# Filler matmuls on the Tensor engine during the idle gaps of the attention phase

A Trainium2 kernel in raw Bass, reviewed for correctness before it was run.

## The reference

~~~python
import numpy as np
import jax
import jax.numpy as jnp
def _softmax(x, axis=-1):
    return jax.nn.softmax(x, axis=axis)
def _gelu(x):
    return jax.nn.gelu(x, approximate=True)
def _silu(x):
    return jax.nn.silu(x)
def _sigmoid(x):
    return jax.nn.sigmoid(x)
def _layernorm(x, axis=-1, eps=1e-05):
    m = jnp.mean(x, axis=axis, keepdims=True)
    v = jnp.var(x, axis=axis, keepdims=True)
    return (x - m) / jnp.sqrt(v + eps)
def _scatter_add(tgt, idx, src, axis=0):
    return tgt.at[idx].add(src)
def _segment_sum(src, seg, n):
    return jax.ops.segment_sum(src, seg, n)
kernel_name = 'mk_macaron_d2_jaxref_r8_bb349e'
def setup_inputs(seed: int=0):
    np.random.seed(seed)
    _w = jnp.asarray
    def _L0_attn_setup():
        import jax, jax.numpy as jnp
        import numpy as np
        import math
        IN_DIM = 128
        LATENT_DIM = 32
        OUT_DIM = 128
        def _kaiming(key, fan_out, fan_in):
            std = math.sqrt(2.0 / fan_in)
            return jax.random.normal(key, (fan_out, fan_in), dtype=jnp.float32) * std
        key = jax.random.key(seed)
        kx, kt, kp, kg = jax.random.split(key, 4)
        x = jax.random.normal(kx, (8, 512, IN_DIM), dtype=jnp.float32)
        W_theta = _kaiming(kt, LATENT_DIM, IN_DIM)
        W_phi = _kaiming(kp, LATENT_DIM, IN_DIM)
        W_g = _kaiming(kg, OUT_DIM, IN_DIM)
        return {'x': x, 'W_theta': W_theta, 'W_phi': W_phi, 'W_g': W_g}
    _L0_attn_in = _L0_attn_setup()
    def _L0_ffn_setup():
        import jax, jax.numpy as jnp
        import numpy as np
        D_IN, D_HID = (128, 512)
        def _ternary(key, shape):
            return jax.random.randint(key, shape, -1, 2).astype(jnp.float32)
        def _tlin(x, w, s):
            return jnp.einsum('bsi,oi->bso', x, w) * s
        key = jax.random.key(seed)
        ks = jax.random.split(key, 12)
        inv = lambda fan: 1.0 / np.sqrt(fan).astype(np.float32)
        return {'x': jax.random.normal(ks[0], (4, 256, D_IN), dtype=jnp.float32), 'w1_w': _ternary(ks[1], (D_HID, D_IN)), 'w1_s': jax.random.uniform(ks[2], (D_HID,), dtype=jnp.float32) * inv(D_IN), 'w2_w': _ternary(ks[3], (D_HID, D_IN)), 'w2_s': jax.random.uniform(ks[4], (D_HID,), dtype=jnp.float32) * inv(D_IN), 'h1_w': _ternary(ks[5], (D_HID, D_HID)), 'h1_s': jax.random.uniform(ks[6], (D_HID,), dtype=jnp.float32) * inv(D_HID), 'h2_w': _ternary(ks[7], (D_HID, D_HID)), 'h2_s': jax.random.uniform(ks[8], (D_HID,), dtype=jnp.float32) * inv(D_HID), 'w3_w': _ternary(ks[9], (D_IN, D_HID)), 'w3_s': jax.random.uniform(ks[10], (D_IN,), dtype=jnp.float32) * inv(D_HID)}
    _L0_ffn_in = _L0_ffn_setup()
    def _L1_attn_setup():
        import jax, jax.numpy as jnp
        import numpy as np
        NUM_HEADS = 16
        THETA = 10000.0
        def _rope(x, theta):
            S, d_k = (x.shape[1], x.shape[-1])
            k = jnp.arange(d_k // 2, dtype=jnp.float32)
            inv_freq = theta ** (-2.0 * k / d_k)
            ang = jnp.arange(S, dtype=jnp.float32)[:, None] * inv_freq
            cos = jnp.cos(ang)[None, :, None, :]
            sin = jnp.sin(ang)[None, :, None, :]
            x_even = x[..., 0::2]
            x_odd = x[..., 1::2]
            y_even = cos * x_even - sin * x_odd
            y_odd = sin * x_even + cos * x_odd
            y = jnp.stack([y_even, y_odd], axis=-1)
            return y.reshape(x.shape)
        key = jax.random.key(seed)
        ks = jax.random.split(key, 5)
        B, S, D = (2, 256, 128)
        std = 1.0 / np.sqrt(D)
        return {'in_features': jax.random.normal(ks[0], (B, S, D), dtype=jnp.float32), 'W_Q': jax.random.normal(ks[1], (D, D), dtype=jnp.float32) * std, 'W_K': jax.random.normal(ks[2], (D, D), dtype=jnp.float32) * std, 'W_V': jax.random.normal(ks[3], (D, D), dtype=jnp.float32) * std, 'W_O': jax.random.normal(ks[4], (D, D), dtype=jnp.float32) * std}
    _L1_attn_in = _L1_attn_setup()
    def _L1_ffn_setup():
        import jax, jax.numpy as jnp
        import numpy as np
        B, L, H = (8, 256, 128)
        E, K, R = (8, 2, 64)
        def _gates(cls_tok, Wr):
            logits = cls_tok @ Wr.T
            top_vals, top_idx = jax.lax.top_k(logits, K)
            neg_inf = jnp.full_like(logits, -jnp.inf)
            rows = jnp.arange(logits.shape[0])[:, None]
            masked = neg_inf.at[rows, top_idx].set(top_vals)
            return jax.nn.softmax(masked, axis=-1)
        key = jax.random.key(seed)
        k1, k2, k3, k4 = jax.random.split(key, 4)
        x = jax.random.normal(k1, (B, L, H), dtype=jnp.float32)
        Wr = jax.random.normal(k2, (E, H), dtype=jnp.float32) * (1.0 / np.sqrt(H))
        A = jax.random.normal(k3, (E, R, H), dtype=jnp.float32) * (1.0 / np.sqrt(H))
        Bw = jax.random.normal(k4, (E, H, R), dtype=jnp.float32) * (1.0 / np.sqrt(R))
        return {'x': x, 'Wr': Wr, 'A': A, 'Bw': Bw}
    _L1_ffn_in = _L1_ffn_setup()
    _d = {'L0_attn_x': _L0_attn_in['x'], 'L0_attn_W_theta': _L0_attn_in['W_theta'], 'L0_attn_W_phi': _L0_attn_in['W_phi'], 'L0_attn_W_g': _L0_attn_in['W_g'], 'L0_ffn_w1_w': _L0_ffn_in['w1_w'], 'L0_ffn_w1_s': _L0_ffn_in['w1_s'], 'L0_ffn_w2_w': _L0_ffn_in['w2_w'], 'L0_ffn_w2_s': _L0_ffn_in['w2_s'], 'L0_ffn_h1_w': _L0_ffn_in['h1_w'], 'L0_ffn_h1_s': _L0_ffn_in['h1_s'], 'L0_ffn_h2_w': _L0_ffn_in['h2_w'], 'L0_ffn_h2_s': _L0_ffn_in['h2_s'], 'L0_ffn_w3_w': _L0_ffn_in['w3_w'], 'L0_ffn_w3_s': _L0_ffn_in['w3_s'], 'L1_attn_W_Q': _L1_attn_in['W_Q'], 'L1_attn_W_K': _L1_attn_in['W_K'], 'L1_attn_W_V': _L1_attn_in['W_V'], 'L1_attn_W_O': _L1_attn_in['W_O'], 'L1_ffn_Wr': _L1_ffn_in['Wr'], 'L1_ffn_A': _L1_ffn_in['A'], 'L1_ffn_Bw': _L1_ffn_in['Bw']}
    _x0 = _d['L0_attn_x']
    _d['L0_attn_x'] = jax.random.normal(jax.random.fold_in(jax.random.key(seed), 1), (16, 256, 128), dtype=_x0.dtype)
    del _x0
    return _d
def reference(L0_attn_x, L0_attn_W_theta, L0_attn_W_phi, L0_attn_W_g, L0_ffn_w1_w, L0_ffn_w1_s, L0_ffn_w2_w, L0_ffn_w2_s, L0_ffn_h1_w, L0_ffn_h1_s, L0_ffn_h2_w, L0_ffn_h2_s, L0_ffn_w3_w, L0_ffn_w3_s, L1_attn_W_Q, L1_attn_W_K, L1_attn_W_V, L1_attn_W_O, L1_ffn_Wr, L1_ffn_A, L1_ffn_Bw):
    def _L0_attn_ref(x, W_theta, W_phi, W_g):
        import jax, jax.numpy as jnp
        import numpy as np
        import math
        IN_DIM = 128
        LATENT_DIM = 32
        OUT_DIM = 128
        def _kaiming(key, fan_out, fan_in):
            std = math.sqrt(2.0 / fan_in)
            return jax.random.normal(key, (fan_out, fan_in), dtype=jnp.float32) * std
        theta_x = jnp.einsum('bnf,lf->bnl', x, W_theta)
        phi_x = jnp.einsum('bnf,lf->bnl', x, W_phi)
        fun_g_x = jnp.einsum('bnf,of->bno', x, W_g)
        scale = 1.0 / math.sqrt(IN_DIM)
        att = jnp.einsum('bnl,bml->bnm', theta_x, phi_x) * scale
        return jnp.einsum('bnm,bmo->bno', att, fun_g_x)
    def _L0_ffn_ref(x, w1_w, w1_s, w2_w, w2_s, h1_w, h1_s, h2_w, h2_s, w3_w, w3_s):
        import jax, jax.numpy as jnp
        import numpy as np
        D_IN, D_HID = (128, 512)
        def _ternary(key, shape):
            return jax.random.randint(key, shape, -1, 2).astype(jnp.float32)
        def _tlin(x, w, s):
            return jnp.einsum('bsi,oi->bso', x, w) * s
        h = jax.nn.silu(_tlin(x, w1_w, w1_s)) * _tlin(x, w2_w, w2_s)
        h = jax.nn.gelu(_tlin(h, h1_w, h1_s), approximate=False)
        h = jax.nn.gelu(_tlin(h, h2_w, h2_s), approximate=False)
        return _tlin(h, w3_w, w3_s)
    def _L1_attn_ref(in_features, W_Q, W_K, W_V, W_O):
        import jax, jax.numpy as jnp
        import numpy as np
        NUM_HEADS = 16
        THETA = 10000.0
        def _rope(x, theta):
            S, d_k = (x.shape[1], x.shape[-1])
            k = jnp.arange(d_k // 2, dtype=jnp.float32)
            inv_freq = theta ** (-2.0 * k / d_k)
            ang = jnp.arange(S, dtype=jnp.float32)[:, None] * inv_freq
            cos = jnp.cos(ang)[None, :, None, :]
            sin = jnp.sin(ang)[None, :, None, :]
            x_even = x[..., 0::2]
            x_odd = x[..., 1::2]
            y_even = cos * x_even - sin * x_odd
            y_odd = sin * x_even + cos * x_odd
            y = jnp.stack([y_even, y_odd], axis=-1)
            return y.reshape(x.shape)
        B, S, D = in_features.shape
        H = NUM_HEADS
        d_k = D // H
        scale = 1.0 / np.sqrt(np.float32(d_k))
        q = jnp.einsum('kd,bsd->bsk', W_Q, in_features).reshape(B, S, H, d_k)
        k = jnp.einsum('kd,bsd->bsk', W_K, in_features).reshape(B, S, H, d_k)
        v = jnp.einsum('vd,bsd->bsv', W_V, in_features).reshape(B, S, H, d_k)
        q = _rope(q, THETA)
        k = _rope(k, THETA)
        q = q.transpose(0, 2, 1, 3)
        k = k.transpose(0, 2, 1, 3)
        v = v.transpose(0, 2, 1, 3)
        scores = jnp.einsum('bhqd,bhkd->bhqk', q, k) * scale
        causal = jnp.tril(jnp.ones((S, S), dtype=bool))
        scores = jnp.where(causal[None, None], scores, -jnp.inf)
        attn = jax.nn.softmax(scores, axis=-1)
        out = jnp.einsum('bhqk,bhkd->bhqd', attn, v)
        out = out.transpose(0, 2, 1, 3).reshape(B, S, D)
        return jnp.einsum('dv,bsv->bsd', W_O, out)
    def _L1_ffn_ref(x, Wr, A, Bw):
        import jax, jax.numpy as jnp
        import numpy as np
        B, L, H = (8, 256, 128)
        E, K, R = (8, 2, 64)
        def _gates(cls_tok, Wr):
            logits = cls_tok @ Wr.T
            top_vals, top_idx = jax.lax.top_k(logits, K)
            neg_inf = jnp.full_like(logits, -jnp.inf)
            rows = jnp.arange(logits.shape[0])[:, None]
            masked = neg_inf.at[rows, top_idx].set(top_vals)
            return jax.nn.softmax(masked, axis=-1)
        gates = _gates(x[:, 0, :], Wr)
        mid = jnp.einsum('blh,erh->belr', x, A)
        expert_out = jnp.einsum('belr,ehr->belh', mid, Bw)
        weighted = jnp.einsum('be,belh->blh', gates, expert_out)
        return x + weighted
    x = L0_attn_x
    x = x + 0.5 * _L0_ffn_ref(_layernorm(x, axis=-1), L0_ffn_w1_w, L0_ffn_w1_s, L0_ffn_w2_w, L0_ffn_w2_s, L0_ffn_h1_w, L0_ffn_h1_s, L0_ffn_h2_w, L0_ffn_h2_s, L0_ffn_w3_w, L0_ffn_w3_s)
    x = x + _L0_attn_ref(_layernorm(x, axis=-1), L0_attn_W_theta, L0_attn_W_phi, L0_attn_W_g)
    x = x + 0.5 * _L0_ffn_ref(_layernorm(x, axis=-1), L0_ffn_w1_w, L0_ffn_w1_s, L0_ffn_w2_w, L0_ffn_w2_s, L0_ffn_h1_w, L0_ffn_h1_s, L0_ffn_h2_w, L0_ffn_h2_s, L0_ffn_w3_w, L0_ffn_w3_s)
    x = x + 0.5 * _L1_ffn_ref(_layernorm(x, axis=-1), L1_ffn_Wr, L1_ffn_A, L1_ffn_Bw)
    x = x + _L1_attn_ref(_layernorm(x, axis=-1), L1_attn_W_Q, L1_attn_W_K, L1_attn_W_V, L1_attn_W_O)
    x = x + 0.5 * _L1_ffn_ref(_layernorm(x, axis=-1), L1_ffn_Wr, L1_ffn_A, L1_ffn_Bw)
    return x
_drawn_inputs = setup_inputs
def setup_inputs(seed=0):
    import zlib
    import numpy as np
    out = dict(_drawn_inputs(seed))
    spreads = {}
    factors = {}
    for name, (base, spread) in spreads.items():
        noise = np.random.default_rng([zlib.crc32(name.encode()), seed]).standard_normal(out[name].shape)
        drawn = base * np.exp(spread * noise) if base else spread * noise
        out[name] = jnp.asarray(drawn.astype(out[name].dtype))
    for name, factor in factors.items():
        out[name] = (out[name] * factor).astype(out[name].dtype)
    return out
~~~

## The kernel before

This version passed the check below.

Parts that the change does not touch are left out, as marked.

~~~python
from contextlib import ExitStack
from dataclasses import dataclass, field
import numpy as np
import concourse.bass as bass
from concourse import mybir
F32 = mybir.dt.float32
F32R = mybir.dt.float32r
BF16 = mybir.dt.bfloat16
ALU = mybir.AluOpType
ACT = mybir.ActivationFunctionType
AX = mybir.AxisListType.X
NB = 16
S = 256
D = 128
HID = 512
NC = 8
TC = 512
NH = 16
DHEAD = 8
EPS = 1e-5
NEG = -1.0e30
SCALE = float(1.0 / np.sqrt(np.float32(DHEAD)))
PARTS = [(0, 1024), (1024, 3072), (3072, 5632)]
@dataclass
class Step:
    name: str
    n: int
    c: int = 0
    j: int = 0
    h: int = 0
    u: int = 0
    g: int = 0
    s: int = 0
    kind: str = ""
    b: int = 0
    b2: int = 0
    i: int = 0
    x: int = 0
    emptied: list = field(default_factory=list)
    emptied2: list = field(default_factory=list)
    given: object = None
    src: object = None
    at: dict = field(default_factory=dict)
    done: float = 0.0
TAKES = {
    "weights": [("V", 2.0, 2.1)], "scan": [("A", 1.9, 2.0)], "second_parts": [("V", 0.6, 0.6)],
    "flag": [("P", 0.1, 0.2), ("V", 0.1, 0.15)], "mark": [("P", 0.1, 0.1)],
    "stat": [("V", 1.39, 1.48)], "power": [("G", 1.02, 1.03)], "scaled": [("V", 0.07, 0.15)],
    "norm": [("V", 0.51, 0.6), ("G", 1.54, 1.57)], "norm_a": [("A", 1.54, 1.65)],
    "xtf": [("P", 0.36, 0.6), ("A", 0.48, 0.59), ("V", 0.6, 0.69)], "xta": [("P", 0.36, 0.6), ("A", 0.48, 0.59)],
    "xtp": [("P", 0.36, 0.6), ("A", 0.48, 0.59)],
    "up": [("P", 0.92, 1.07)], "silu": [("A", 0.57, 0.68)], "mul": [("V", 0.66, 0.75)],
    "split": [("A", 0.49, 0.6), ("V", 0.6, 0.69)], "hid": [("P", 0.92, 1.07)], "gelu": [("A", 0.69, 0.66)],
    "down": [("P", 0.92, 1.07)], "y": [("A", 0.57, 0.67)], "back": [("P", 0.37, 0.6), ("V", 0.6, 0.68)],
    "theta": [("P", 0.98, 1.05), ("A", 0.48, 0.57)], "phi": [("P", 0.44, 0.71), ("A", 0.32, 0.43)],
    "pg": [("P", 0.99, 1.06), ("A", 0.26, 0.36)], "att0": [("P", 1.08, 1.15), ("V", 0.6, 0.68)],
    "table": [("P", 1.1, 1.3), ("V", 0.6, 0.68)], "logit": [("P", 0.37, 0.55), ("V", 0.85, 0.95)],
    "tanh": [("A", 0.09, 0.2)], "gate": [("V", 0.14, 0.23)], "pick": [("G", 2.75, 2.82)], "pick_b": [("G", 1.25, 1.3)],
    "expert": [("P", 0.42, 0.6), ("V", 0.33, 0.41)],
    "qk": [("P", 0.95, 1.02), ("V", 1.9, 2.05)], "turned": [("G", 1.23, 1.27)],
    "cast0": [("A", 0.52, 0.62), ("S", 0.95, 0.95), ("D", 2.5)], "rest0": [("G", 1.11, 1.16)],
    "cast1": [("A", 0.52, 0.62), ("S", 0.95, 0.95), ("D", 2.5)],
    "rest1": [("G", 1.12, 1.16), ("S", 0.95, 0.95), ("D", 2.3)], "reloc": [("S", 2.95, 2.95), ("D", 3.6)],
    "value": [("P", 0.83, 1.05), ("A", 0.48, 0.59)], "vexp": [("A", 0.31, 0.41)], "ones": [("G", 2.64, 2.7)],
    "pass1": [("P", 0.35, 0.51), ("V", 0.868, 0.95)], "peak": [("V", 0.88, 1.0)],
    "max_out": [("P", 0.22, 0.29), ("V", 0.2, 0.27), ("S", 1.18, 1.18), ("D", 3.2)],
    "pass2": [("P", 0.18, 0.34), ("A", 0.69, 0.81), ("G", 0.59, 0.63)],
    "weigh": [("P", 0.79, 0.86), ("A", 0.27, 0.38)], "ot_out": [("S", 0.45, 0.45), ("D", 6.6)],
    "vl_in": [("S", 1.12, 1.12), ("D", 3.7)], "recip": [("V", 1.66, 1.74)], "norm_out": [("G", 0.68, 0.72)],
    "proj": [("P", 0.64, 0.71), ("V", 0.33, 0.41)], "store": [("S", 0.9, 0.9)], "sel": [("S", 0.5, 0.5)],
    "spread": [("P", 3.6, 3.8), ("V", 2.15, 2.3)],
}
HOPS = {"P": 0.06, "V": 0.04, "A": 0.04, "G": 0.08, "S": 0.05}
BESIDE = ("norm",)
KINDS = {"up": "r", "hid": "r", "down": "r", "pass1": "h", "pass2": "h"}
TABLES = {"silu": "silu", "gelu": "gelu", "pass2": "exp"}
AHEAD = 0.0
KEPT = 4
QUEUED = 1.5
LEAD = 14
QUEUE = [(0, 0), (0, 1), (0, 2)] + [(p, c - 3 * p) for c in range(3, NC) for p in (0, 1)] + [(1, 5), (1, 6), (1, 7)]
class Ring:
    def __init__(self, ids):
        self.ids, self.i = list(ids), -1
        self.free = {k: [] for k in self.ids}
    def get(self, order):
        while True:
            for k in range(len(self.ids)):
                i = self.ids[(self.i + 1 + k) % len(self.ids)]
                free = self.free[i]
                if free is not None and order.left(free) <= order.clock["P"] + AHEAD:
                    self.i = self.ids.index(i)
                    self.free[i] = None
                    return i, free
            yield
class Order:
    def __init__(self):
        self.steps, self.count = [], {}
        self.clock = dict.fromkeys("PVAGS", 0.0)
        self.lnr = Ring(range(3))
        self.xtr = Ring(range(2))
        self.sr = Ring((6, 7))
        self.gr = Ring(range(3))
        self.l0r = Ring(range(1))
        self.moer = Ring(range(2))
        self.xpr = Ring(range(2))
        self.rope = Ring(range(1))
        self.yr = Ring(range(1))
        self.bank = [[] for _ in range(6)]
        self.jobs = []
        self.l0_done = set()
        self.queue = list(QUEUE)
        self.ups = 0
        self.last_down = {}
        self.dead = []
        self.first = None
        self.turn = {"prep": 0, "reloc": 0, "peaks": 0, "probs": 0}
        self.qfree = [None] * KEPT
        self.vfree = [None] * KEPT
        self.otfree = [[], []]
        self.vcfree = [[], []]
        self.hmfree = []
        self.pbfree = [[], [], [], []]
        self.outs = [0] * NC
        self.table = self.pe = ""
        self.lay()
    def put(self, name, **k):
        n = self.count.get(name, 0)
        self.count[name] = n + 1
        st = Step(name, n, **k)
        self.steps.append(st)
        src = list(st.src) if isinstance(st.src, (list, tuple)) else [st.src]
        if name in ("hid", "down"):
            src = src[st.x:st.x + 2]
        ready = max([s.at["A"] if s.name in ("cast0", "cast1") else s.done for s in src if s is not None]
                    + [self.left(st.emptied)])
        later = self.left(st.emptied2)
        t = ready
        for i, (eng, us, *way) in enumerate(TAKES[name]):
            if eng == "D":
                t += us
                continue
            if eng == "P":
                kind = KINDS.get(name, "f")
                self.clock["P"] += 0.08 * (kind != "h" and self.pe == "h")
                self.pe = kind
            if eng == "A":
                table = "gelu" if name == "tanh" and self.table == "silu" else TABLES.get(name, self.table)
                self.clock["A"] += 1.29 * (table != self.table)
                self.table = table
            if i or name == "up":
                t = max(t, later - 0.45 * (name == "up"))
            s0 = max((ready if name in BESIDE else t) + HOPS[eng], self.clock[eng])
            self.note(eng, s0, s0 + us, name)
            self.clock[eng] = s0 + us
            t = st.at[eng] = s0 + way[0]
        st.done = max([t] + [st.at[e] for e in st.at if name in BESIDE])
        return st
    def note(self, eng, a, z, name):
        pass
    def left(self, steps):
        return max([s.at["A"] if s.name == "pass2" else s.at["V"] - 0.25 if s.name == "logit" else s.done
                    for s in steps or []] + [0.0])
    def add(self, prio, job):
        self.jobs.append((prio, len(self.steps), job))
    def run(self):
        while self.jobs:
            n = len(self.steps)
            self.jobs.sort(key=lambda j: (j[0]() if callable(j[0]) else j[0], j[1]))
            for j in list(self.jobs):
                if next(j[2], "end") == "end":
                    self.jobs.remove(j)
                if len(self.steps) > n:
                    break
            else:
                self.clock["P"] += 0.1
                assert self.clock["P"] < 1e4, "no job can go on"
    def until(self, t):
        while self.clock["P"] + AHEAD < t:
            yield
    def single(self):
        while True:
            ok = [b for b in range(6) if self.bank[b] is not None and self.left(self.bank[b]) <= self.clock["P"] + AHEAD]
            if ok:
                b = min(ok, key=lambda b: self.left(self.bank[b]))
                free, self.bank[b] = self.bank[b], None
                return b, free
            yield
    def pair(self, eng):
        while True:
            for b in (4, 2, 0):
                if self.clock[eng] < self.clock["P"] + QUEUED and self.bank[b] is not None and self.bank[b + 1] is not None and self.left(self.bank[b] + self.bank[b + 1]) <= self.clock["P"] + AHEAD:
                    return b
            yield
    def layer_norm(self, kind, c, src):
        i, free = yield from self.lnr.get(self)
        st = self.put("stat", kind=kind, c=c, i=i, emptied=free, src=src)
        yield from self.until(st.done - 0.5)
        st = self.put("power", kind=kind, c=c, i=i, src=st)
        yield from self.until(st.done - 0.3)
        if kind == "n":
            st = self.put("scaled", c=c, i=i, src=st)
        nm = self.put("norm_a" if kind == "n" else "norm", kind=kind, c=c, i=i, src=st)
        yield from self.until(nm.done)
        return i, nm
    def feed(self, s, box):
        p, c = box["ffn"]
        while p and c not in self.l0_done:
            yield
        i, nm = yield from self.layer_norm("f", c, None)
        b, free = yield from self.sr.get(self)
        xt = self.put("xtf", c=c, s=s, i=i, b=b, emptied=free, src=nm)
        self.lnr.free[i] = [xt]
        self.sr.free[b] = [xt]
        box["xt"] = xt
    def next_feed(self, s):
        if not self.queue:
            return None
        box = {"ffn": self.queue.pop(0)}
        self.add(1, self.feed(s, box))
        return box
    def stream(self, s):
        box = self.next_feed(s)
        while box:
            p, c = box["ffn"]
            first = (p, c) == QUEUE[0]
            while "xt" not in box:
                yield
            xt = box["xt"]
            yield from self.until(xt.done)
            parts, last = [], None
            for j in range(4):
# ... lines 233 to 238 left out
                self.bank[b], self.bank[b2] = [si], [h]
                if last is not None:
                    parts.append(self.put("split", c=c, j=j - 1, s=s, g=0, i=last.i, src=last))
                    self.gr.free[last.i] = [parts[-1]]
                last = h
                if first and j < 2:
                    self.put("weights", j=1 + j)
                if first and j > 1:
                    self.put("scan", j=j - 2)
            parts.append(self.put("split", c=c, j=3, s=s, g=0, i=h.i, src=h))
            self.gr.free[h.i] = [parts[-1]]
            box = self.next_feed(s)
            for lay in range(2):
                nxt = []
                for j in range(4):
                    b, free = yield from self.single()
                    for x in (0, 2):
                        yield from self.until(parts[x + 1].done)
                        mm = self.put("hid", c=c, j=j, x=x, g=lay, s=s, b=b, emptied=free, src=parts)
                        if not x:
                            yield
                    ge = self.put("gelu", c=c, j=j, g=lay, b=b, src=mm)
                    nxt.append(self.put("split", c=c, j=j, g=1 + lay, s=s, b=b, src=ge))
                    self.bank[b] = [nxt[-1]]
                    yield
                    if first and lay == 0 and j == 1:
                        self.put("scan", j=2)
                parts = nxt
                if first and lay == 0:
                    self.put("second_parts")
                    b, free = yield from self.sr.get(self)
# ... lines 270 to 275 left out
            for x in (0, 2):
                yield from self.until(parts[x + 1].done)
                mm = self.put("down", c=c, s=s, x=x, b=b, emptied=free, src=parts)
                if not x:
                    yield
            self.last_down[s] = mm
            self.bank[b] = None
            self.add(2, self.ending(p, c, b, mm))
        if self.first is None:
            self.first = s
        self.dead.append(mm)
    def ending(self, p, c, b, mm):
        _, free = yield from self.yr.get(self)
# ... lines 289 to 353 left out
    def prepare(self, c, src):
# ... lines 355 to 367 left out
        for side in (1, 0):
            if a is not None:
                yield from self.until(a.at["G"] - 1.0)
            b, free = yield from sr.get(self)
# ... lines 372 to 387 left out
    def opening(self):
        for n in range(KEPT):
            m = 1 if n < 3 else 2
            while len(self.dead) < m:
                yield
            yield from self.until(self.dead[m - 1].done)
            self.qfree[n] = self.vfree[n] = [self.put("ones", i=n, x=m, src=self.dead[m - 1])]
        self.put("sel")
    def attend(self, u, prep, va):
        while self.turn["reloc"] != u or self.qfree[u % KEPT] is None:
            yield
        yield from self.until(max(self.left(self.qfree[u % KEPT]), prep.done - 0.5))
# ... lines 400 to 402 left out
        self.add(self.lead, self.peaks(u, rl))
        while self.vfree[u % KEPT] is None:
            yield
        yield from self.until(self.left(self.vfree[u % KEPT]))
        self.put("vexp", u=u, src=va, emptied=self.vfree[u % KEPT])
        self.vfree[u % KEPT] = None
    def lead(self):
        return 5.5 if self.count.get("pass1", 0) < self.count.get("pass2", 0) + LEAD else 6.5
    def peaks(self, u, rl):
        while self.turn["peaks"] != u:
            yield
        yield from self.until(rl.done)
        for i in range(8):
            k = yield from self.pair("V")
            p1 = self.put("pass1", u=u, g=i, src=rl, b=k, emptied=self.bank[k] + self.bank[k + 1])
            self.bank[k] = self.bank[k + 1] = [p1]
            yield
# ... lines 420 to 431 left out
    def probs(self, u, mx):
        while self.turn["probs"] != u or len(self.dead) < 2:
            yield
        ps = []
        for i in range(8):
            if i > 3 and i % 2 == 0:
                yield from self.until(ps[i - 3].done)
                yield from self.weigh(u, i // 2 - 2)
            while self.pbfree[i % 4] is None:
                yield
            k = yield from self.pair("A")
            p2 = self.put("pass2", u=u, g=i, b=k, src=mx, emptied=self.bank[k] + self.bank[k + 1],
                          emptied2=self.pbfree[i % 4])
            self.pbfree[i % 4] = None
# ... lines 446 to 462 left out
    def fin(self, u, w):
        yield from self.until(w.done)
        if u < NB - 1:
            o = self.put("ot_out", u=u, c=u // 2, src=w)
            self.otfree[u % 2] = [o]
        while self.vcfree[u % 2] is None:
            yield
        if u < NB - 1:
# ... lines 471 to 496 left out
class Once:
    def __init__(self, e, seen=None):
        self.e, self.seen = e, dict(seen or {})
    def wait_ge(self, sem, n):
        if n > 0 and self.seen.get(id(sem), 0) < n:
            self.e.wait_ge(sem, n)
            self.seen[id(sem)] = n
def build(nc, I, out):
    order = Order()
    with ExitStack() as ctx:
        def sb(name, shape, dt=F32):
            return ctx.enter_context(nc.sbuf_tensor(name, shape, dt))
        def sem(name):
            return ctx.enter_context(nc.semaphore(name))
        X = sb("X", [128, 32, D])
        IDN = sb("IDN", [128, 128])
        IDB = sb("IDB", [128, 128], BF16)
        IM = sb("IM", [128, 2, 128], BF16)
        MK = sb("MK", [128, 2, 2, 128], BF16)
        SC = sb("SC", [128, 17])
        TH = sb("TH", [128, 32])
        PG = sb("PG", [128, 160])
        WR = sb("WR", [128, 8])
        WQ = sb("WQ", [128, 3, 128])
        WO = sb("WO", [128, 128])
        COS = sb("COS", [128, S])
        SIN = sb("SIN", [128, S])
        MHALF = sb("MHALF", [128, 4])
        ST = sb("ST", [128, 3, 4, 6])
        MV = sb("MV", [128, 3, 4, 2])
        VE = sb("VE", [128, 3, 4])
        RS = sb("RS", [128, 3, 4])
        NR = sb("NR", [128, 3, 4])
        XN = sb("XN", [128, 3, 4, 128])
        XT = sb("XT", [128, 2, TC])
        TOP = sb("TOP", [128, 2, 2, 8])
        WHO = sb("WHO", [128, 2, 2, 8], mybir.dt.uint32)
        BOTH = sb("BOTH", [1, 2, 2, 2], mybir.dt.uint32)
        DF = sb("DF", [128, 2, 2])
        TT = sb("TT", [128, 2, 2])
        GS = sb("GS", [128, 2, 2, 2])
        PT = sb("PT", [128, 8, 128])
        WT = sb("WT", [128, 2, 128])
        WB = sb("WB", [128, 2, 2, 128])
        FL = sb("FL", [128, 3])
        FS = sb("FS", [128, 4])
        FI = sb("FI", [1, 1], mybir.dt.int32)
        Y = sb("Y", [128, TC])
        THT = sb("THT", [32, TC])
        PH = sb("PH", [128, 4, 160])
        MM = sb("MM", [32, 2, 128])
        XP = sb("XP", [128, 2, TC])
        AE = XT[:, 0, :].rearrange("p (k d) -> p k d", k=4)
        BT = XT[:, 1, :].rearrange("p (k d) -> p k d", k=4)
        MASKS = XP[:, 0, :].rearrange("p (k d) -> p k d", k=4)
        RA = sb("RA", [128, 2, TC])
        MX = sb("MX", [128, 2, 3, NH])
        HM = sb("HM", [128, 2, 2, NH], BF16)
        MT = sb("MT", [32, 2, S], BF16)
        def staged(stack, name, shape, dt=F32):
            return stack.enter_context(nc.sbuf_tensor(name, shape, dt))
# ... lines 558 to 560 left out
        VS = sb("VS", [128, 32, 128])
        CB = sb("CB", [128, 2, 3, TC], BF16)
        first = ExitStack()
        XH, XL, PH_, PL_ = {}, {}, {}, {}
# ... lines 565 to 570 left out
        G = staged(first, "G", [128, 3, TC])
        WH = staged(first, "WH", [128, 5632], F32R)
        WL = staged(first, "WL", [128, 5632], F32R)
        first.close()
        QS, KS, VA = {}, {}, {}
# ... lines 576 to 579 left out
        PB = sb("PB", [128, 4, 3, 2, 128])
        OT = [sb(f"OT{n}", [128, 4, S]) for n in range(2)]
        VC = sb("VC", [128, 2, S])
        LC = sb("LC", [128, 2, S])
        SEL = sb("SEL", [128, 8, 128])
        PSA = ctx.enter_context(nc.psum_tensor("PSA", [128, 8, 512], F32))
        DQ = nc.dram_tensor("dq", [NB, 6, 2, 8, 8, S], BF16)
        DKK = nc.dram_tensor("dk", [NB, 6, 2, 8, 8, S], BF16)
        DO = nc.dram_tensor("do", [NB, 4, 32, 4, S], F32)
# ... lines 589 to 624 left out
        nth_down, k = {}, 0
        for st in order.steps:
            if st.name == "down" and st.x:
                k += 1
                nth_down[id(st)] = k
        x_age, ages, nth_x, k = {}, {}, {}, 0
        for st in order.steps:
            ages[id(st)] = x_age.get(st.c, 0)
            if st.name in ("back", "att0", "expert", "proj"):
                k += 1
                x_age[st.c] = nth_x[id(st)] = k
        def emptied(w, steps):
            for st in steps:
                m = st.n + 1
                if st.name == "xtf":
# ... lines 640 to 670 left out
                elif st.name == "max_out":
                    w.wait_ge(v_mt, m)
                elif st.name == "pass1":
                    w.wait_ge(v_mx, m)
                elif st.name == "pass2":
                    w.wait_ge(a_prob, m)
                elif st.name == "weigh":
# ... lines 678 to 687 left out
        def ffns_dead(w, n):
            for st in order.dead[:n]:
                w.wait_ge(p_down, nth_down[id(st)])
        def tensor(e, w, steps, lo):
# ... lines 692 to 697 left out
            for st in steps:
# ... lines 699 to 710 left out
                elif st.name == "up":
# ... lines 712 to 714 left out
                    emptied(w, st.emptied)
                    term(bank(b), 128 * j, XH[st.s][:, :], XL[st.s][:, :], 0, True, True).then_inc(p_up, 1)
                    emptied(w, st.emptied2)
                    term(bank(st.b2), 512 + 128 * j, XH[st.s][:, :], XL[st.s][:, :], 0, True, True).then_inc(p_up, 1)
                elif st.name == "hid":
                    H, L = PH_[st.s, "ab"[g]], PL_[st.s, "ab"[g]]
# ... lines 721 to 728 left out
                elif st.name == "down":
                    H, L = PH_[st.s, "a"], PL_[st.s, "a"]
# ... lines 731 to 742 left out
                elif st.name == "flag":
                    w.wait_ge(v_sec, 2)
                    w.wait_ge(g_c, 1)
                    emptied(w, st.emptied)
                    e.matmul(PSA[0:1, b, 0:1], FL[:, 0:1], FS[:, 3:4], start=True, stop=True).then_inc(p_flag, 1)
                elif st.name == "theta":
                    w.wait_ge(a_xt, st.src.n + 1)
                    w.wait_ge(s_w[4], n_w4)
                    emptied(w, st.emptied)
                    e.matmul(PSA[0:32, b, :], TH[:, :], XT[:, st.x, :], start=True, stop=True).then_inc(p_theta, 1)
                elif st.name == "phi":
                    emptied(w, st.emptied)
                    for j in range(2):
                        k = 2 * st.h + j
                        t = e.matmul(PSA[:, b, 160 * j:160 * j + 160], XT[:, st.x, 128 * k:128 * k + 128], PG[:, :],
                                     start=True, stop=True)
                    t.then_inc(p_phi, 1)
                elif st.name == "pg":
                    w.wait_ge(a_phi, st.src.n + 1)
                    emptied(w, st.emptied)
                    for h in range(2):
                        for j in range(2):
                            k = 2 * h + j
                            t = e.matmul(PSA[0:32, b, 128 * h:128 * h + 128], PH[:, k, 0:32], PH[:, k, 32:160],
                                         start=(j == 0), stop=(j == 1))
                    t.then_inc(p_pg, 1)
                elif st.name == "att0":
                    w.wait_ge(a_pg, st.src[0].n + 1)
                    w.wait_ge(a_theta, st.src[1].n + 1)
                    emptied(w, st.emptied)
                    for k in range(4):
                        t = e.matmul(PSA[:, b, 128 * k:128 * k + 128], THT[:, 128 * k:128 * k + 128],
                                     MM[:, k // 2, :], start=True, stop=True)
                    t.then_inc(p_att0, 1)
                elif st.name == "logit":
                    w.wait_ge(a_xt, st.src.n + 1)
                    w.wait_ge(s_w[4], n_w4)
                    emptied(w, st.emptied)
                    for h in range(2):
                        t = e.matmul(PSA[:, b, 8 * h:8 * h + 8],
                                     XT[:, st.x, 256 * h:256 * h + 1].to_broadcast([128, 128]), WR[:, :],
                                     start=True, stop=True)
                    t.then_inc(p_logit, 1)
                elif st.name == "table":
                    w.wait_ge(s_w[4], n_w4)
                    emptied(w, st.emptied)
                    for k in range(4):
                        R = slice(64 * st.x, 64 * st.x + 64)
                        t = e.matmul(PSA[:, b, 128 * k:128 * k + 128], AE[R, k, :], BT[R, k, :], start=True, stop=True)
                    t.then_inc(p_table, 1)
                elif st.name == "expert":
                    w.wait_ge(g_wb, 4 * st.src.n + 2 * st.h + 2)
                    emptied(w, st.emptied)
                    for k in range(2):
                        m = 256 * st.h + 128 * k
                        t = e.matmul(PSA[:, b, 128 * k:128 * k + 128], XT[:, st.x, m:m + 128], WB[:, st.i, st.h, :],
                                     start=True, stop=True)
                    t.then_inc(p_expert, 1)
                elif st.name == "qk":
                    w.wait_ge(a_xp, st.src.n + 1)
                    w.wait_ge(s_w[4], n_w4)
                    emptied(w, st.emptied)
                    e.matmul(bank(b), WQ[:, g, :], XP[:, st.x, :], start=True, stop=True).then_inc(p_qk, 1)
                elif st.name == "value":
                    emptied(w, st.emptied)
                    for k in range(4):
                        t = e.matmul(PSA[:, b, 128 * k:128 * k + 128], XP[:, st.x, 128 * k:128 * k + 128], WQ[:, 2, :],
                                     start=True, stop=True)
                    t.then_inc(p_value, 1)
                elif st.name == "pass1":
                    K, Q = KS[u % KEPT], QS[u % KEPT]
                    w.wait_ge(s_qs[u % KEPT], 64 * (u // KEPT + 1))
                    w.wait_ge(g_c, 4)
                    emptied(w, st.emptied)
                    for k in range(2):
                        for h in range(2):
                            e.matmul(PSA[:, b + h, 0:384].rearrange("p (t k) -> p t k", t=3)[:, 0::2, 64 * k:128],
                                     IM[64 * h:64 * h + 64, k, :], MK[64 * h:64 * h + 64, k, :, 64 * k:128],
                                     start=(k == 0), stop=False, skip_group_check=True)
                    for h in range(2):
                        e.matmul(PSA[:, b + h, 0:128], Q[64 * h:64 * h + 48, g, 0:128], K[64 * h:64 * h + 48, g, 0:128],
                                 start=False, stop=False, skip_group_check=True)
                    for h in range(2):
                        t = e.matmul(PSA[:, b + h, 128:384], Q[64 * h:64 * h + 48, g, 128:256],
                                     K[64 * h:64 * h + 48, g, :], start=False, stop=True, skip_group_check=True)
                    t.then_inc(p_pass1, 1)
                elif st.name == "max_out":
                    w.wait_ge(v_peak, 3 * st.src.n + 3)
                    emptied(w, st.emptied)
                    T = PSA[0:32, b, 0:128].bitcast(BF16)
                    for k in range(2):
                        t = e.transpose(T[:, 128 * k:128 * k + 128], HM[:, k, :, :].rearrange("p m h -> p (m h)"),
                                        IDB[:, :])
                    t.then_inc(p_max, 1)
                elif st.name == "pass2":
                    K, Q = KS[u % KEPT], QS[u % KEPT]
                    w.wait_ge(s_m[u % KEPT], 32 * (u // KEPT + 1))
                    emptied(w, st.emptied)
                    for k in range(2):
                        for h in range(2):
                            o = PSA[:, b + h, 0:384].rearrange("p (t q) -> p t q", t=3)
                            t = e.matmul(o[:, 1, :] if k else o[:, 0::2, :],
                                         K[64 * h:64 * h + 50, g, 128 * k:128 * k + 128],
                                         Q[64 * h:64 * h + 50, g, 128 * k:256], start=(k == 0), stop=True,
                                         skip_group_check=True)
                    t.then_inc(p_pass2, 1)
                elif st.name == "weigh":
                    V = VA[u % KEPT]
                    w.wait_ge(g_sel, 8 * u + 2 * g + 2)
                    w.wait_ge(a_vexp, u + 1)
                    emptied(w, st.emptied)
                    for k in range(2):
                        for v in range(4):
                            P = PB[:, (2 * g + v // 2) % 4, :, v % 2, :]
                            t = e.matmul(PSA[32 * v:32 * v + 32, b, 128 * k:256], V[:, k, 4 * g + v, :],
                                         P[:, 1, :] if k else P[:, 0::2, :], start=(k == 0), stop=(k == 1))
                    t.then_inc(p_weigh, 1)
                elif st.name == "spread":
                    w.wait_ge(a_ot, st.src.n + 1)
                    w.wait_ge(s_sel, 16)
                    emptied(w, st.emptied)
                    for k in range(2):
                        for q in range(4):
                            t = e.matmul(PSA[:, b, 256 * k:256 * k + 256], SEL[:, 4 * k + q, :], OT[u % 2][:, q, :],
                                         start=(q == 0), stop=(q == 3))
                    t.then_inc(p_spread, 1)
                elif st.name == "proj":
                    if st.src.name == "spread":
                        w.wait_ge(v_on, 2)
                    else:
                        w.wait_ge(g_on, st.src.n + 1)
                    emptied(w, st.emptied)
                    for k in range(2):
                        t = e.matmul(PSA[:, b, 128 * k:128 * k + 128], VC[:, u % 2, 128 * k:128 * k + 128], WO[:, :],
                                     start=True, stop=True)
                    t.then_inc(p_proj, 1)
        def vector(e, w):
            for st in order.steps:
                n, c, b, i, u, g = st.n, st.c, st.b, st.i, st.u, st.g
                if st.name == "stat":
                    w.wait_ge(s_x[c], 16)
                    w.wait_ge(v_x, ages[id(st)])
                    for s in st.emptied:
                        w.wait_ge({"xtf": p_xtf, "xta": p_xta, "xtp": p_xtp}[s.name], s.n + 1)
                    for j in range(4):
                        t = e.bn_stats(ST[:, i, j, :], X[:, 4 * c + j, :])
                    t.then_inc(v_stat, 1)
                    w.wait_ge(v_stat, 3 * n + 1)
                    for j in range(4):
                        t = e.bn_aggr(MV[:, i, j, :], ST[:, i, j, :])
                    t.then_inc(v_stat, 1)
                    w.wait_ge(v_stat, 3 * n + 2)
                    e.tensor_scalar(VE[:, i, :], MV[:, i, :, 1], EPS, None, ALU.add).then_inc(v_stat, 1)
# ... lines 896 to 974 left out
                elif st.name == "qk":
# ... lines 976 to 978 left out
                    for k, T in enumerate((COS, SIN)):
                        T = T[:, :].rearrange("p (o s) -> p o s", o=1).to_broadcast([128, 2, S])
# ... lines 981 to 983 left out
                    e.stream_shuffle(RA[:, 1, :], RA[:, 1, :], [r ^ 8 for r in range(32)]).then_inc(v_turn, 1)
                elif st.name == "pass1":
                    w.wait_ge(p_pass1, n + 1)
                    e.tensor_reduce(MX[:, u % 2, :, :].rearrange("p t (l g) -> p l t g", l=2)[:, :, :, g],
                                    PSA[:, b:b + 2, 0:384].rearrange("p l (t k) -> p l t k", t=3), AX,
                                    ALU.max).then_inc(v_mx, 1)
                elif st.name == "peak":
                    M = MX[:, u % 2, :, :]
# ... lines 992 to 1015 left out
        def scalar(e, w):
            for st in order.steps:
                n, c, b, i, u, g = st.n, st.c, st.b, st.i, st.u, st.g
                if st.name == "norm_a":
# ... lines 1020 to 1044 left out
                elif st.name == "y":
                    w.wait_ge(p_down, nth_down[id(st.src)])
                    w.wait_ge(p_back, n)
                    e.activation(Y[:, :], bank(b), ACT.Copy, scale=SC[:, 16:17]).then_inc(a_y, 1)
                elif st.name == "weights" and st.j:
                    a, z = PARTS[st.j]
                    w.wait_ge(s_w[1 + st.j], 16)
# ... lines 1052 to 1098 left out
                elif st.name == "vexp":
# ... lines 1100 to 1104 left out
                    e.activation(VA[u % KEPT][:, :, :, 0:8],
                                 VS[:, 2 * u:2 * u + 2, :].rearrange("p k (h d) -> p k h d", h=NH),
                                 ACT.Copy).then_inc(a_vexp, 1)
                elif st.name == "pass2":
                    w.wait_ge(p_pass2, n + 1)
                    ffns_dead(w, 2)
# ... lines 1111 to 1121 left out
        def gpsimd(e, w):
            e.memset(FS[:, 3:4], 1.0).then_inc(g_c, 1)
            e.memset(MHALF[:, :], -0.5).then_inc(g_c, 1)
            for st in order.steps:
# ... lines 1126 to 1136 left out
                elif st.name == "mark":
                    w.wait_ge(s_w[0], 32)
                    e.tensor_copy(IDB[:, :], IDN[:, :])
                    w.wait_ge(s_w[4], n_w4)
                    e.tensor_copy(IM[:, :, :].rearrange("p a q -> p (a q)"),
# ... lines 1142 to 1174 left out
                elif st.name == "pass2":
                    P = PB[:, n % 4, 0:2, :, :].rearrange("p t l q -> p (t l) q")
# ... lines 1177 to 1182 left out
        def sync(e, w):
# ... lines 1184 to 1198 left out
            def spread(st, part):
                for h in range(2):
                    to = (DQ, DKK)[st.g][2 * st.c + h, places[st.g][part]].rearrange("t l w g s -> (l w g) t s")
                    m = to.shape[1]
                    e.dma_start(to, CB[:, st.g, part, S * h:S * h + S].rearrange("p (o s) -> p o s", o=1).to_broadcast(
                        [128, m, S])).then_inc(s_dk[st.c % 2][st.g], 16)
            for st in order.steps:
                n, c, u = st.n, st.c, st.u
                if st.name == "cast0":
# ... lines 1208 to 1215 left out
                elif st.name == "reloc":
# ... lines 1217 to 1219 left out
                    for s in st.emptied:
                        if s.name == "pass2":
                            w.wait_ge(p_pass2, s.n + 1)
                    for T, src in ((KS, DKK), (QS, DQ)):
# ... lines 1224 to 1248 left out
        block = ctx.enter_context(nc.Block())
        split = next(i for i, st in enumerate(order.steps) if st.name == "mark")
        @block.sync
        def _(e):
            sync(e, Once(e))
        @block.tensor
        def _(e):
            w = Once(e)
            tensor(e, w, order.steps[:split], True)
            w.wait_ge(v_flag, 1)
            some = e.value_load(FI[0:1, 0:1], min_val=0, max_val=128)
            with e.If(some < 1):
                tensor(e, Once(e, w.seen), order.steps[split:], False)
            with e.Else():
                tensor(e, Once(e, w.seen), order.steps[split:], True)
        @block.vector
        def _(e):
# ... lines 1266 to 1272 left out
def kernel(**inputs):
# ... lines 1274 to 1276 left out
    T = lambda a: np.ascontiguousarray(a.T)
# ... lines 1278 to 1311 left out
    I = {k: nc.dram_tensor(f"in_{k}", v.shape, mybir.dt.from_np(v.dtype), kind="ExternalInput").ap()
         for k, v in arrays.items()}
    out = nc.dram_tensor("out_0", (NB, S, D), F32, kind="ExternalOutput").ap()
# ... lines 1315 to 1318 left out
~~~

## The change

The change keeps the PE array busy while the attention phase waits on other engines, so that its clock stays at the full rate. The planner measures each modelled PE gap and inserts a `keep` step that covers about 65% of what remains after a 0.3 µs margin. Each `keep` issues identity-by-identity bf16 matmuls into columns 384:512 of the bank last used by `pass1` or `pass2`. Those two steps use only columns 0:384, so the results are discarded.

~~~diff
--- before.py
+++ after.py
@@ -77,8 +77,9 @@
 AHEAD = 0.0
 KEPT = 4
 QUEUED = 1.5
 LEAD = 14
+FILLED = 0.65
 QUEUE = [(0, 0), (0, 1), (0, 2)] + [(p, c - 3 * p) for c in range(3, NC) for p in (0, 1)] + [(1, 5), (1, 6), (1, 7)]
 class Ring:
     def __init__(self, ids):
         self.ids, self.i = list(ids), -1
@@ -122,8 +123,9 @@
         self.hmfree = []
         self.pbfree = [[], [], [], []]
         self.outs = [0] * NC
         self.table = self.pe = ""
+        self.idle_from, self.spare = 0.0, None
         self.lay()
     def put(self, name, **k):
         n = self.count.get(name, 0)
         self.count[name] = n + 1
@@ -150,13 +152,24 @@
                 self.table = table
             if i or name == "up":
                 t = max(t, later - 0.45 * (name == "up"))
             s0 = max((ready if name in BESIDE else t) + HOPS[eng], self.clock[eng])
+            if eng == "P":
+                self.fill(s0)
+                self.idle_from = s0 + us
             self.note(eng, s0, s0 + us, name)
             self.clock[eng] = s0 + us
             t = st.at[eng] = s0 + way[0]
+        if name in ("pass1", "pass2") and len(self.dead) == 2:
+            self.spare = st.b
         st.done = max([t] + [st.at[e] for e in st.at if name in BESIDE])
         return st
+    def fill(self, t):
+        n = int((t - self.idle_from - 0.3) * FILLED / 0.06)
+        if n > 3 and self.spare is not None:
+            k = self.count.get("keep", 0)
+            self.count["keep"] = k + 1
+            self.steps.insert(-1, Step("keep", k, x=n, b=self.spare))
     def note(self, eng, a, z, name):
         pass
     def left(self, steps):
         return max([s.at["A"] if s.name == "pass2" else s.at["V"] - 0.25 if s.name == "logit" else s.done
@@ -825,8 +838,11 @@
                     for h in range(2):
                         t = e.matmul(PSA[:, b + h, 128:384], Q[64 * h:64 * h + 48, g, 128:256],
                                      K[64 * h:64 * h + 48, g, :], start=False, stop=True, skip_group_check=True)
                     t.then_inc(p_pass1, 1)
+                elif st.name == "keep":
+                    for _ in range(st.x):
+                        e.matmul(PSA[:, b, 384:512], IDB[:, :], IDB[:, :], start=True, stop=True, skip_group_check=True)
                 elif st.name == "max_out":
                     w.wait_ge(v_peak, 3 * st.src.n + 3)
                     emptied(w, st.emptied)
                     T = PSA[0:32, b, 0:128].bitcast(BF16)
~~~

## The check

The check is the build for the chip, then a run in the instruction-level simulator with its race detector on. The run must end, and the outputs must be finite and agree with the reference within bounds. The ways it can end:

A. it passes
B. a data race: two accesses to the same memory (SBUF, PSUM or DRAM) that nothing orders, a PSUM bank conflict among them
C. a semaphore race: a wait that different increments can meet, or an increment or clear that is not ordered with a wait and can change what the wait sees
D. deadlock or hang: instructions wait on each other for ever, whether the build finds the cycle, the simulator stops, or the run times out
E. NaN or inf turns up in an output or on the way
F. wrong values: finite, but they differ from the reference by more than the check allows
G. a read of memory that was never written or still holds another tile's data, or an access out of bounds
H. the build refuses the kernel: no space, an operand or instruction that the hardware rules do not allow, or a check of the builder such as low-precision accumulation
I. the chip stops the program with an error

## The review, before the run

**Planner.** `put` appends the step first, so `self.steps.insert(-1, ...)` places `keep` directly before the PE step that follows the gap. `idle_from` and `spare` are set before `self.lay()`. `Step` accepts `x` and `b`. `keep` has no `TAKES` entry, but it never goes through `put`. The visible engine loops select by name, so the other engines skip it. The counts `n` of other steps come from `self.count` per name, so their semaphore numbers do not move.

**Semaphores.** `keep` neither waits nor increments. No existing count changes and no new deadlock can arise. The same lack means that nothing orders it against another engine, except PE program order.

**Operand IDB.** GpSimd writes it under `mark`. `spare` becomes set only at a `pass1` or `pass2`, and `pass1` holds `w.wait_ge(g_c, 4)` on PE, where it also needs `IM`, written after `IDB`. Every `keep` follows such a step in PE order, so the read looks covered.

**Shapes.** Both operands are 128x128 bf16 and the output is 128 fp32 columns inside one bank. This is legal, and `skip_group_check=True` matches the neighbouring code.

**Written bits.** `start=True` clears the bits of the whole bank, but `keep` stands between steps and never inside a `pass1` group. The next `pass1` or `pass2` in the bank opens with `start=(k == 0)`. Values in 0:384 survive.

**Bytes.** The `pass1` reader takes `PSA[:, b:b + 2, 0:384]`, and `pass2` writes 0:384. Columns 384:512 are not shared with either. If another step took the same bank at full width while `spare` still named it, live data would be overwritten. The visible users of banks 0 to 5 after the FFNs are the pairs, but some allocation code is not shown.

**Bank, the place that deserves the least trust.** `self.spare = st.b` names the bank of the latest `pass1` or `pass2`, exactly the one whose result is about to be drained. For `pass1`, Vector waits on `w.wait_ge(p_pass1, n + 1)` and then reduces banks b and b+1, modelled at 0.868 µs. For `pass2`, Scalar waits on `p_pass2`, modelled at 0.69 µs.

The planner protects a bank through `self.bank[k] = self.bank[k + 1] = [p1]`, and PE later calls `emptied(w, st.emptied)`, which waits on `v_mx` or `a_prob`. `keep` bypasses both: it holds no bank, has an empty `emptied` list and calls no wait.

Take a gap right after a `pass1`. `n > 3` needs `(gap - 0.3) * 0.65 / 0.06 >= 4`, a gap of about 0.67 µs. At least four matmuls then issue as soon as `pass1` retires, about 0.24 µs of writes to bank b on all 128 partitions. Vector begins its reduce about 0.04 µs after `pass1` and is still inside it. If Vector has a backlog its read comes later, yet it is still unordered with `keep`: both follow `pass1` and neither follows the other. Such gaps are expected, because each `pass1` costs PE 0.35 µs against 0.868 µs on Vector, and `max_out` must wait for `peak`.

The Trainium skill's "PSUM — Partial Sum Buffer" page says that two engines on one bank and quadrant at once collide even at disjoint columns, and that guarding must go by bank and not by address. Free columns therefore give no protection. A detector that works by bank must report PE's write against Vector's or Scalar's read. A pass would require it to compare byte ranges only.

**Numerics.** The products are never read, and identity times identity is finite.

Chances: A 9%, B 83%, C 1%, D 1%, E 1%, F 2%, G 1%, H 1%, I 1%.

Forecast: B

## The result

The version failed with a data race.

~~~text
PsumBankConflict: PSUM bank conflict (core 0): DVE READ(PSA) and the earlier PE WRITE(PSA) both use PSUM bank 4, partitions 0-31, and nothing orders them: the earlier instruction is PE instruction #1852 and engine DVE is only synchronized with PE instructions through #1829. Two engines may not access one 2048-byte PSUM bank within the same 32-partition quadrant at the same time, reads included and whether or not their bytes overlap (here partitions 0-127 on PE and 0-127 on DVE): the bank is one single-ported RAM per partition and the hardware does not arbitrate. On trn2 the NEFF runs to completion and NRT reports TRAINIUM_NC_ERROR_TYPE_PSUM_COLLISION (NRT_EXEC_COMPLETED_WITH_ERR, code 1004), a colliding read can return corrupted data and a colliding Activation or DVE write is mostly dropped; measured for every pairing of a PE write, an Activation read or write and a DVE read or write in one block, clean across quadrants and across banks. Order the two with a semaphore wait, or put them on different banks. (neuron-cc's scheduler fences such pairs, in a pass concourse does not run; Tile serializes the accesses to each PSUM bank.)
Prior Instruction I-2848 :  PE Matmult out=[dt.float32@PSA_set+2432:[[4096, 128], [1, 128]]] in=[dt.bfloat16@IDB_set:[[128, 128], [1, 128]], dt.bfloat16@IDB_set:[[128, 128], [1, 128]]] start_tensor_calc=True stop_tensor_calc=True tile_size=(128, 128) tile_position=(0, 0) 
Current Instruction I-13542 : DVE TensorReduce wait:S[p_pass1]>=3 out=[dt.float32@MX_set+2:[[96, 128], [8, 2], [16, 3]]] in=[dt.float32@PSA_set+2048:[[4096, 128], [512, 2], [128, 3], [1, 128]]] op=AluOpType.max axis=AxisListType.X  update:S[v_mx]++1
~~~

## The repair

A later version passed the same check. Against the failing version:

~~~diff
--- before.py
+++ after.py
@@ -118,19 +118,19 @@
         self.turn = {"prep": 0, "reloc": 0, "peaks": 0, "probs": 0}
         self.qfree = [None] * KEPT
         self.vfree = [None] * KEPT
         self.otfree = [[], []]
         self.vcfree = [[], []]
         self.hmfree = []
         self.pbfree = [[], [], [], []]
         self.outs = [0] * NC
         self.table = self.pe = ""
-        self.idle_from, self.spare = 0.0, None
+        self.idle_from = 0.0
         self.lay()
     def put(self, name, **k):
         n = self.count.get(name, 0)
         self.count[name] = n + 1
         st = Step(name, n, **k)
         self.steps.append(st)
         src = list(st.src) if isinstance(st.src, (list, tuple)) else [st.src]
         if name in ("hid", "down"):
             src = src[st.x:st.x + 2]
@@ -153,28 +153,31 @@
             if i or name == "up":
                 t = max(t, later - 0.45 * (name == "up"))
             s0 = max((ready if name in BESIDE else t) + HOPS[eng], self.clock[eng])
             if eng == "P":
                 self.fill(s0)
                 self.idle_from = s0 + us
             self.note(eng, s0, s0 + us, name)
             self.clock[eng] = s0 + us
             t = st.at[eng] = s0 + way[0]
-        if name in ("pass1", "pass2") and len(self.dead) == 2:
-            self.spare = st.b
         st.done = max([t] + [st.at[e] for e in st.at if name in BESIDE])
         return st
     def fill(self, t):
-        n = int((t - self.idle_from - 0.3) * FILLED / 0.06)
-        if n > 3 and self.spare is not None:
+        free = {b: f for b, f in [*enumerate(self.bank), *self.sr.free.items()] if f}
+        if not free or not self.count.get("mark"):
+            return
+        b = min(free, key=lambda b: self.left(free[b]))
+        n = int((t - max(self.idle_from, self.left(free[b]) + 0.06) - 0.15) * FILLED / 0.06)
+        if n > 1:
+            self.note("P", max(self.idle_from, self.left(free[b]) + 0.06), max(self.idle_from, self.left(free[b]) + 0.06) + 0.06 * n, "keep")
             k = self.count.get("keep", 0)
             self.count["keep"] = k + 1
-            self.steps.insert(-1, Step("keep", k, x=n, b=self.spare))
+            self.steps.insert(-1, Step("keep", k, x=n, b=b, emptied=free[b]))
     def note(self, eng, a, z, name):
         pass
     def left(self, steps):
         return max([s.at["A"] if s.name == "pass2" else s.at["V"] - 0.25 if s.name == "logit" else s.done
                     for s in steps or []] + [0.0])
     def add(self, prio, job):
         self.jobs.append((prio, len(self.steps), job))
     def run(self):
         while self.jobs:
@@ -834,20 +837,22 @@
                                      start=(k == 0), stop=False, skip_group_check=True)
                     for h in range(2):
                         e.matmul(PSA[:, b + h, 0:128], Q[64 * h:64 * h + 48, g, 0:128], K[64 * h:64 * h + 48, g, 0:128],
                                  start=False, stop=False, skip_group_check=True)
                     for h in range(2):
                         t = e.matmul(PSA[:, b + h, 128:384], Q[64 * h:64 * h + 48, g, 128:256],
                                      K[64 * h:64 * h + 48, g, :], start=False, stop=True, skip_group_check=True)
                     t.then_inc(p_pass1, 1)
                 elif st.name == "keep":
+                    w.wait_ge(g_c, 4)
+                    emptied(w, st.emptied)
                     for _ in range(st.x):
-                        e.matmul(PSA[:, b, 384:512], IDB[:, :], IDB[:, :], start=True, stop=True, skip_group_check=True)
+                        e.matmul(PSA[:, b, 0:128], IDB[:, :], IDB[:, :], start=True, stop=True)
                 elif st.name == "max_out":
                     w.wait_ge(v_peak, 3 * st.src.n + 3)
                     emptied(w, st.emptied)
                     T = PSA[0:32, b, 0:128].bitcast(BF16)
                     for k in range(2):
                         t = e.transpose(T[:, 128 * k:128 * k + 128], HM[:, k, :, :].rearrange("p m h -> p (m h)"),
                                         IDB[:, :])
                     t.then_inc(p_max, 1)
                 elif st.name == "pass2":
~~~

## Which parts matter

Each of these was run through the same check:

- only the part of the repair at lines 162 to 163 (from `if name in ("pass1", "pass2") and len(self.dead) == 2:`) of the failing version: passed the check
- only the part of the repair at lines 167 to 171 (from `n = int((t - self.idle_from - 0.3) * FILLED / 0.06)`) of the failing version: failed with a data race ("RaceCondition: Single-core race (core 0) / READ(IDB) without proper synchronization with prior op WRITE(IDB) which is Pool instruction #17, but this READ is only synchronized with Pool instructions through #14. / Prior Instruction I-16888 :  PL TensorCopy wait:S[s_w0]>=32 out=[dt.bfloat16@IDB_set:[[128, 128], [1, 128]]] in=[dt.float32@IDN_set:[[128, 128], [1, 128]]] ")
- only the part of the repair at lines 843 to 844 (from `for _ in range(st.x):`) of the failing version: failed with a data race, as before

## Why

**The fault.** `put` records the bank of the latest scores step with `self.spare = st.b`. `fill` then inserts `Step("keep", k, x=n, b=self.spare)` before the next PE step. In `tensor`, a `keep` only issues matmuls into `PSA[:, b, 384:512]`. It calls no `wait_ge`, and its `emptied` list is the empty default. The target is therefore a bank that another engine may still have to drain, and nothing holds PE back until the drain ends.

**The message, counted out.**
- The PE write starts at offset 2432 = 4·512 + 384, which is bank 4, column 384. Its operands are `IDB` twice, so it is a `keep` matmul.
- The DVE read starts at 2048 = 4·512 and spans two banks, so it is the `tensor_reduce` of `PSA[:, b:b + 2, 0:384]` with b = 4.
- It waits on `S[p_pass1]>=3`. By `w.wait_ge(p_pass1, n + 1)` this is n = 2, the third `pass1`. The output offset `MX_set+2` agrees with g = 2 in the first sequence.

The third `pass1` fills banks 4 and 5 and increments `p_pass1`. That orders DVE after PE through #1829. PE goes on to the `keep`, whose matmul #1852 writes bank 4. The reduce and the `keep` both follow `pass1`, and neither follows the other. The two use different columns of bank 4, but the message says that distinct bytes do not matter.

**What the repair does.** The new `fill` chooses among banks whose entry in `self.bank` or `self.sr.free` is a non-empty list of steps that free the bank. It passes that list on as `emptied=free[b]`. The new `keep` branch calls `emptied(w, st.emptied)`, which for a `pass1` bank means a wait on `v_mx` and for a `pass2` bank a wait on `a_prob`. For those banks PE writes only after the reader has finished. A later user of the bank is also on PE and comes after in program order. This is a real ordering, not a silenced check.

**What the part runs decide.**
- Removing the two lines that set `spare` passes. `spare` then stays `None`, `self.spare is not None` is never true, and no `keep` exists. The run shows that `keep` causes the fault, but this part drops the feature.
- The new `fill` alone fails on `IDB`. In the failing version a `keep` always followed a `pass1` or `pass2`, and `pass1` waits on `g_c`. The new `fill` asks only for `self.count.get("mark")`, a fact about the planner's list and not about Pool. `w.wait_ge(g_c, 4)` answers this second hazard, which the new placement creates.
- The new `keep` branch alone fails as before, because `emptied` over an empty list waits for nothing.

So the working filler needs the freeing list from `fill` together with the waits in `tensor`.

**Lines apart from the fault.** The constants 0.15 and `n > 1`, and the `self.note` call, set how much is filled or shown. Dropping `spare` from the initial line is tidying. Columns `0:128` instead of `384:512`, and dropping `skip_group_check`, do not order anything; neither was run by itself.

**Not settled.** What lies between #1829 and #1852 is not printed. Whether a `keep` would also have met the ScalarE read after a `pass2` is not run, since the output shows one conflict only. The new `fill` with the `g_c` wait but without `emptied` is not run either.

## On a chip

Yes, whenever a `keep` matmul and the reduce overlap in time. The Trainium skill's "PSUM — Partial Sum Buffer" page measures a TensorE write against a VectorE read in one bank and quadrant, disjoint columns included, as a `PSUM_COLLISION`: the run ends with status 1004 and the reader mostly gets wrong data, which here would be the maxima in `MX`. That the two overlap is possible by the planner's times, since the reduce is modelled at 0.868 µs right after `pass1`, but the message has the `keep` write as the earlier access and no chip run is shown.

## The review in hindsight

The review was right in letter, cause and place. The deciding step was to follow the bank and not the columns: it set `self.spare = st.b` against `w.wait_ge(p_pass1, n + 1)` and found that `keep` "holds no bank, has an empty `emptied` list and calls no wait". From there it stated that both accesses follow `pass1` and neither follows the other, which is what the tool reported. It also closed the `IDB` read for this version through the `g_c` wait in `pass1`. The part run with the new `fill` alone shows that this protection came from the placement.

One step was looser than it read. The review wrote that "A pass would require it to compare byte ranges only." A pass could also have come about if the planner found no gap of about 0.67 µs at a point where PE had not yet waited for the reader of the `spare` bank. The review called such gaps "expected" from modelled times and did not count one out.

It also left the gate `len(self.dead) == 2` unmentioned. That gate keeps `spare` unset until both streams have appended their last `down`, which bears on the doubt it left open about other users of the bank.

## What to carry to other kernels

When filler or warm-up matmuls with 128x128 operands are added to the Tensor engine, treat their throwaway output as a real write: it needs a free bank and an order after that bank's last user on every other engine, like any other user. Free columns in a PSUM bank are not free while another engine reads the bank in the same 32-partition quadrant, because, as the conflict message says, the two conflict whether or not the bytes overlap. When the placement of such work changes, check its inputs again: here moving it lost the `g_c` wait that had covered `IDB`, and the run with the new placement alone raced there.
